# A change to a kernel

A Trainium2 kernel in raw Bass. Each change is traced through the code before it is run; then its result is given, and at the end why.

## The inputs

The reference program's inputs, by name, type and shape:

~~~text
L0_attn_hidden_states: float32 [2, 512, 512]
L0_attn_in_proj_w: float32 [18560, 512]
L0_attn_conv_w: float32 [10240, 1, 4]
L0_attn_conv_b: float32 [10240]
L0_attn_dt_bias: float32 [128]
L0_attn_D: float32 [128]
L0_attn_norm_w: float32 [8192]
L0_attn_out_proj_w: float32 [512, 8192]
L0_ffn_W_q: int32 [512, 512]
L0_ffn_scales: float32 [512, 8]
L0_ffn_zeros: float32 [512, 8]
L0_ffn_mask: int32 [512, 512]
L0_ffn_scale2: float32 [512, 1]
L0_ffn_bias: float32 [512]
L1_attn_Wq: float32 [4096, 512]
L1_attn_Wk: float32 [1024, 512]
L1_attn_Wv: float32 [1024, 512]
L1_attn_Wo: float32 [512, 4096]
L1_ffn_gate_wq: int32 [1376, 512]
L1_ffn_up_wq: int32 [1376, 512]
L1_ffn_down_wq: int32 [512, 1376]
L1_ffn_gate_scale: float32 [1376]
L1_ffn_up_scale: float32 [1376]
L1_ffn_down_scale: float32 [512]
~~~

## The kernel

This version passes the check below. Parts that the changes do not touch are left out, as marked.

~~~python
from collections import namedtuple
from contextlib import ExitStack
import concourse.bass as bass
from concourse import mybir
F32 = mybir.dt.float32
F16 = mybir.dt.float16
BF16 = mybir.dt.bfloat16
I32 = mybir.dt.int32
ALU = mybir.AluOpType
ACT = mybir.ActivationFunctionType
AX = mybir.AxisListType
P = 128
HS = 512
KT = HS // P
NB = 2
T = 512
TOK = NB * T
TT = TOK // P
CH = T // P
NG = 8
# ... lines 21 to 30 left out
def rest(words):
    return words.bitcast(F16)[..., 0::2]
# ... lines 33 to 35 left out
    def sb(self, name, shape, dt=F32, ctx=None):
        return (ctx or self.ctx).enter_context(self.nc.sbuf_tensor(name, shape, dt))
    def sem(self, name):
        return self.ctx.enter_context(self.nc.semaphore(name))
def product(nc, out, lhs, rhs, first, last, skip=False):
    nc.tensor.matmul(out, lhs[0], rhs[0], start=first, stop=False, skip_group_check=skip)
# ... lines 42 to 45 left out
def tile_at(g, m):
    if isinstance(g, int) and not 0 <= 16 * g + m <= LAST_TILE:
        return None
    gg, mm = g + m // 16, m % 16
    return Tile(g * 16 + m, gg, mm // 8, mm % 8, gg * 2 + mm // 8)
def is_last_unit(t):
    return isinstance(t.u, int) and t.u == NG * NB - 1
CONV_X = [0, 1, 2, 4, 5, 7, 8, 9]
CONV_B, CONV_C = 3, 6
def conv_of_slot(s, kind):
    if kind == "x":
        return s.u * 10 + (5 + (s.i if is_last_unit(s) else CONV_X[s.i]))
    return s.u * 10 + (5 + (CONV_B if kind == "B" else CONV_C))
# ... lines 59 to 71 left out
def wait(eng, sem, value):
    if not (isinstance(value, int) and value <= 0):
        eng.wait_ge(sem, value)
class Scan:
    def __init__(self, k, io, aw, ctx):
        self.k, self.nc, self.io = k, k.nc, io
        def sb(name, shape, dt=F32):
            return k.sb(name, shape, dt, ctx)
# ... lines 80 to 83 left out
        self.wo_lo = [sb(f"wolo{i}", [P, HS], F16) for i in range(XT)]
# ... lines 85 to 95 left out
        S = k.sem
# ... lines 97 to 102 left out
        self.step = S("step")
        self.wx_ok, self.wz_ok, self.wo_ok, self.wo_lead = S("wx_ok"), S("wz_ok"), S("wo_ok"), S("wo_lead")
        self.xp_ready, self.tap_done, self.conv_step, self.xc_done = S("xp_ready"), S("tap_done"), S("conv_step"), S("xc_done")
    def hold(self, sp, sem, value):
        sp.wait_ge(sem, value)
        sp.sem_inc(self.step, 1)
    def load_bc(self, sp, g, j):
        sp.dma_start(self.wx[j][:], self.io["w_xbc"][bass.ds(g, 1), j].squeeze(0)).then_inc(self.wbc_in[j], 16)
    def load_wx(self, sp, g, i):
        if not (isinstance(g, int) and g == 0):
# ... lines 113 to 117 left out
    def load_wo(self, sp, g, i):
        if not (isinstance(g, int) and g * XT + i < 2):
# ... lines 120 to 127 left out
    def load_ecs(self, sp, t):
        j = t.i % 4
        if not (isinstance(t.n, int) and t.n < 2):
# ... lines 131 to 151 left out
    def project(self, w, b, bank, sem):
        k, x = self.k, slice(b * T, (b + 1) * T)
        for kt in range(KT):
            mm = product(self.nc, k.bank[bank][:, :], (lead(w[:, kt]), rest(w[:, kt])), (k.xhi[:, kt, x], k.xlo[:, kt, x]),
                         kt == 0, kt == KT - 1)
        mm.then_inc(sem, 1)
    def tap(self, act, q, bank, dst, g, b, j):
        act.wait_ge(self.xp_ready, q + 1)
        self.nc.scalar.activation(dst[:], self.k.bank[bank][:, :], ACT.Identity, scale=self.taps[:, bass.ds(g, 1), b, j, 3:4].squeeze(1),
                                  bias=self.taps[:, bass.ds(g, 1), b, j, 4:5].squeeze(1)).then_inc(self.tap_done, 1)
# ... lines 162 to 172 left out
def setup(k, io, sc):
    nc = k.nc
    with ExitStack() as tmp:
# ... lines 176 to 197 left out
        first = [(0, 0, sc.xcB), (1, 1, sc.xcC[0]), (2, 2, sc.xc[0]), (3, 3, sc.xc[1]), (4, 6, sc.xc[2])]
        def tokens(b):
            return slice(b * T, (b + 1) * T)
        with nc.Block() as block:
# ... lines 202 to 242 left out
            def _(pe):
                pe.wait_ge(dt_in, 16 * 2)
                for b in range(NB):
                    for kt in range(KT):
                        if b == 0:
                            pe.wait_ge(hid_in[kt], 16)
                        elif kt == 0:
# ... lines 250 to 252 left out
                def project(q):
                    tile, bank, _ = first[q]
                    pe.wait_ge(sc.wx_ok, tile + 1)
                    sc.project(sc.wx[tile], 0, bank, sc.xp_ready)
# ... lines 257 to 276 left out
                project(0)
                project(1)
                turn_table(0)
                turn_table(1)
                project(2)
                turn_table(2)
                project(3)
                turn_table(3)
                project(4)
# ... lines 286 to 288 left out
            def _(act):
# ... lines 290 to 295 left out
                def exp_of(b):
                    act.wait_ge(v, 6 * b + NEG)
                    nc.scalar.activation(t1[:, tokens(b)], t1[:, tokens(b)], ACT.Exp).then_inc(a, 1)
                def log_of(b):
                    act.wait_ge(a, 5 * b + EXP)
                    nc.scalar.activation(t1[:, tokens(b)], t1[:, tokens(b)], ACT.Ln, bias=1.0).then_inc(a, 1)
                def decays(b):
                    act.wait_ge(v, 6 * b + CUM)
                    nc.scalar.activation(ecsT[:, tokens(b)], cs[:, tokens(b)], ACT.Exp).then_inc(a, 1)
                    for c in range(CH * b, CH * b + CH):
                        s = slice(c * P, (c + 1) * P)
                        last = nc.scalar.activation(wdecT[:, s], cs[:, s], ACT.Exp, scale=-1.0,
                                                    bias=cs[:, (c + 1) * P - 1:(c + 1) * P])
                    last.then_inc(a, 1)
                    nc.scalar.activation(cdT[:, CH * b:CH * b + CH], cs[:, b * T + P - 1:(b + 1) * T:P], ACT.Exp).then_inc(a, 1)
# ... lines 311 to 315 left out
                def tap(q):
                    tile, bank, dst = first[q]
# ... lines 318 to 339 left out
                for q in range(5):
                    sc.silu(act, q, first[q][2])
            @block.vector
            def _(dve):
# ... lines 344 to 371 left out
                def conv(q):
                    tile, bank, dst = first[q]
# ... lines 374 to 408 left out
class Linear:
    def __init__(self, k, io, sc, free, ctx):
# ... lines 411 to 419 left out
        self.mean16 = k.sb("mean16", [P, P], F16, ctx)
        self.sc_ones = sc.ones
        S = k.sem
# ... lines 423 to 463 left out
    def ones(self, act):
        self.nc.scalar.activation(self.mean16[:], self.sc_ones[:], ACT.Copy, scale=1.0 / P).then_inc(self.ones_ok, 1)
# ... lines 466 to 484 left out
def mixer(k, io, sc, aw):
    nc = k.nc
    with ExitStack() as tmp:
        def sb(name, shape, dt=F32):
            return k.sb(name, shape, dt, tmp)
        E = [sb(f"E{i}", [P, 2, CH, P]) for i in range(4)]
# ... lines 491 to 495 left out
        yhi = [sb(f"yhi{i}", [P, T], F16) for i in range(2)]
        ylo = [sb(f"ylo{i}", [P, T], F16) for i in range(2)]
# ... lines 498 to 504 left out
        S = k.sem
        y_ready, st_ready, xt_ready, z_ready = S("y_ready"), S("st_ready"), S("xt_ready"), S("z_ready")
        out_half, cb_ready, bt_ready, ss_ready = S("out_half"), S("cb_ready"), S("bt_ready"), S("ss_ready")
        clip_done, exp_done, sq_done, hi_done, gz_done, bt_done = S("clip_done"), S("exp_done"), S("sq_done"), S("hi_done"), S("gz_done"), S("bt_done")
# ... lines 509 to 513 left out
        def slots(eng, first, slot):
            first()
# ... lines 516 to 530 left out
        def bank_SS(units, b):
            return Y if isinstance(units, int) and units == NG * NB else k.bank[ring_bank(b, USE_SS)]
        def next_unit(s):
            return None if is_last_unit(s) else Tile(s.u * 8 + 8, s.g + s.b, 1 - s.b, 0, s.u + 1)
        with nc.Block() as block:
            @block.sync
            def _(sp):
                def first():
# ... lines 539 to 587 left out
                def slot(g, m):
                    s = tile_at(g, m)
                    more = not (isinstance(s.g, int) and s.g == NG - 1)
# ... lines 591 to 617 left out
                slots(sp, first, slot)
            @block.tensor
            def _(pe):
# ... lines 621 to 641 left out
                def turn_x(g, m):
                    t = tile_at(g, m)
                    pe.wait_ge(sc.xc_done, conv_of_tile(g, m) + 1)
                    wait(pe, s_step, 3 * t.n)
# ... lines 646 to 648 left out
                def gate(t):
                    pe.wait_ge(sc.wz_ok, t.g * XT + (t.i + 1))
                    wait(pe, y_done, t.n)
                    sc.project(sc.wz[t.i], t.b, 2, z_ready)
# ... lines 653 to 684 left out
                def first():
# ... lines 686 to 711 left out
                def slot(g, m):
# ... lines 713 to 716 left out
                    if s.i == 0 and not (isinstance(s.u, int) and s.u == 0):
# ... lines 718 to 720 left out
                    if t:
                        free_bank(s)
                        pe.wait_ge(sc.wx_ok, t.g * CT + (t.i + 3))
                        sc.project(sc.wx[2 + t.i], t.b, ring_bank(s.b, x_use(s)), sc.xp_ready)
# ... lines 725 to 731 left out
                    if nu and s.i == 2:
                        pe.wait_ge(sc.conv_step, 3 * (conv_of_slot(s, "B") - 2) + 3)
                        pe.wait_ge(sc.wx_ok, nu.g * CT + 1)
                        sc.project(sc.wx[0], nu.b, ring_bank(s.b, USE_B), sc.xp_ready)
                    if nu and s.i == 4:
                        pe.wait_ge(sc.conv_step, 3 * (conv_of_slot(s, "C") - 2) + 3)
                        pe.wait_ge(sc.wx_ok, nu.g * CT + 2)
                        sc.project(sc.wx[1], nu.b, ring_bank(s.b, USE_C), sc.xp_ready)
# ... lines 740 to 746 left out
                slots(pe, first, slot)
# ... lines 748 to 777 left out
            def _(act):
                def decays(t):
                    act.wait_ge(sc.csr_in[t.i % 2], (t.g * 8 + (t.b * 4 + t.i // 2 + 1)) * 16)
                    for h in range(2):
                        for c in range(CH):
                            ins = nc.scalar.activation(E[t.i % 4][:, h, c], sc.csr[t.i % 2][:, h, c * P:(c + 1) * P], ACT.Relu,
                                                       scale=-1.0, bias=head(sc.cst, t, c, h))
                    ins.then_inc(clip_done, 1)
                def exps(t):
                    act.wait_ge(clip_done, t.n + 1)
                    nc.scalar.activation(E[t.i % 4][:], E[t.i % 4][:], ACT.Exp, scale=-1.0).then_inc(exp_done, 1)
# ... lines 789 to 793 left out
                def leading(t):
                    nc.scalar.activation(yhi[t.i % 2][:], u[t.i % 2][:], ACT.Copy, scale=chan(sc.nw, t)).then_inc(hi_done, 1)
# ... lines 796 to 801 left out
                def first():
                    decays(tile_at(0, 0))
                    decays(tile_at(0, 1))
                    exps(tile_at(0, 0))
# ... lines 806 to 808 left out
                def slot(g, m):
                    s = tile_at(g, m)
                    if m % 2 == 0:
                        for d in (1, 2):
                            if tile_at(g, m + d):
                                exps(tile_at(g, m + d))
# ... lines 815 to 819 left out
                    if t:
                        q = conv_of_slot(s, "x")
                        wait(act, y_done, s.n)
# ... lines 823 to 856 left out
                slots(act, first, slot)
# ... lines 858 to 879 left out
            def _(dve):
                def masked(t):
                    dve.wait_ge(exp_done, t.n + 1)
# ... lines 883 to 914 left out
                def add_output(units, b, half):
                    if half == 0:
                        dve.wait_ge(rstd_done, units)
                        dve.wait_ge(sc.resid_in, 16)
                    dve.wait_ge(out_half, units * 16 - (1 - half))
                    for c in (2 * half, 2 * half + 1):
                        add_chunk(b, c)
                def first():
# ... lines 923 to 928 left out
                    masked(tile_at(0, 0))
                    turned_x(tile_at(0, 1))
                def slot(g, m):
                    s, n1, n2, n3 = (tile_at(g, m + d) for d in range(4))
                    nu = next_unit(s)
                    ended = s.i == 0 and not (isinstance(s.u, int) and s.u == 0)
# ... lines 935 to 941 left out
                    if n1:
                        state(n1, 1)
                        state(n1, 2)
                        masked(n1)
                    if ended:
                        mean_square(s.u, s.b)
                    def taps(kind, dst, t, j, behind=(None, None)):
                        q = conv_of_slot(s, kind)
                        bank = ring_bank(s.b, x_use(s) if kind == "x" else USE_B if kind == "B" else USE_C)
# ... lines 951 to 970 left out
                    if ended:
                        for half in range(2):
                            add_output(s.u, 1 - s.b, half)
# ... lines 974 to 994 left out
                slots(dve, first, slot)
# ... lines 996 to 1021 left out
            def _(pool):
# ... lines 1023 to 1032 left out
                def accumulate(t):
# ... lines 1034 to 1037 left out
                    wait(pool, acc_done, t.n)
# ... lines 1039 to 1042 left out
                def first():
# ... lines 1044 to 1046 left out
                def slot(g, m):
                    s, mm = tile_at(g, m), m % 16
                    more = not (isinstance(s.g, int) and s.g == NG - 1)
# ... lines 1050 to 1054 left out
                    if s.i == 0 and not (isinstance(s.u, int) and s.u == 0):
# ... lines 1056 to 1096 left out
                slots(pool, first, slot)
# ... lines 1098 to 1106 left out
class LayerNorm:
    def __init__(self, k, name):
# ... lines 1109 to 1113 left out
        S = k.sem
        self.stats_done, self.aggr_done, self.var_eps = S(name + "stats_done"), S(name + "aggr_done"), S(name + "var_eps")
        self.rstd_done, self.shift_done, self.normed = S(name + "rstd"), S(name + "shift"), S(name + "normed")
        self.turned, self.hi, self.lo = S(name + "turned"), S(name + "hi"), S(name + "lo")
# ... lines 1118 to 1125 left out
    def remainder(self, dve, t, bank, e):
        dve.wait_ge(self.turned, e + 1)
# ... lines 1128 to 1137 left out
        self.nc.gpsimd.tensor_tensor(rstd, rstd, self.k.mhalf[:], ALU.pow).then_inc(self.rstd_done, 1)
        pool.wait_ge(self.rstd_done, e + 1)
        self.nc.gpsimd.tensor_scalar(self.shift[:, one], self.mv[:, e % TT, 0:1], rstd, -1.0,
                                     ALU.mult, ALU.mult).then_inc(self.shift_done, 1)
    def normalise(self, act, t, e):
        act.wait_ge(self.shift_done, e + 1)
        self.nc.scalar.activation(self.k.resid[:, t], self.k.resid[:, t], ACT.Identity, scale=self.rstd[:, e % TT:e % TT + 1],
                                  bias=self.shift[:, e % TT:e % TT + 1]).then_inc(self.normed, 1)
    def leading(self, act, t, bank, e):
        act.wait_ge(self.turned, e + 1)
        self.nc.scalar.copy(self.k.xhi[:, :, t * P:(t + 1) * P],
                            bank[:, :].rearrange("p (i t) -> p i t", t=P)).then_inc(self.hi, 1)
    def turn(self, pe, t, bank, e):
        pe.wait_ge(self.normed, e + 1)
        for i in range(KT):
            mm = self.nc.tensor.transpose(bank[:, i * P:(i + 1) * P], self.k.resid[:, t, i * P:(i + 1) * P], self.k.ident[:])
        mm.then_inc(self.turned, 1)
# ... lines 1155 to 1164 stand in the diff
    def __init__(self, k, io, ctx):
        self.k, self.nc, self.io = k, k.nc, io
        def sb(name, shape, dt=F32):
            return k.sb(name, shape, dt, ctx)
        self.wq, self.wkv = [sb("wq0", [P, KT, HS])], [sb("wkv0", [P, KT, 2 * P])]
        self.cos, self.sin, self.mask = sb("cos", [P, T]), sb("sin", [P, T]), sb("causal", [P, P])
        S = k.sem
        self.tabs_in, self.w_in, self.wo_in = S("tabs_in"), [S(f"aw_in{i}") for i in range(2)], [S(f"awo_in{i}") for i in range(2)]
        self.w_ok = S("aw_ok")
    def other_buffers(self, ctx):
        def sb(name, shape):
            return self.k.sb(name, shape, F32, ctx)
        self.wq.append(sb("wq1", [P, KT, HS]))
        self.wkv.append(sb("wkv1", [P, KT, 2 * P]))
        self.wo = [sb(f"awo{i}", [P, QH, HS]) for i in range(2)]
    def load_kv(self, sp, g, s):
# ... lines 1181 to 1191 left out
    def split(self, s, i):
        w = self.wkv[s][:] if i == 0 else (self.wq if i < 3 else self.wo)[s][:, 0:2] if i % 2 else (self.wq if i < 3 else self.wo)[s][:, 2:4]
        self.nc.gpsimd.tensor_tensor(rest(w), w, lead(w), ALU.subtract).then_inc(self.w_ok, 1)
# ... lines 1195 to 1198 left out
        pool.wait_ge(self.w_in[0], 32)
        self.split(0, 1)
        self.split(0, 2)
    def split_first_wo(self, pool):
        pool.wait_ge(self.wo_in[0], 16)
        self.split(0, 3)
        self.split(0, 4)
def attention(k, io, aw):
    nc = k.nc
    with ExitStack() as tmp:
        def sb(name, shape, dt=F32):
            return k.sb(name, shape, dt, tmp)
        wq, wkv, wo = aw.wq, aw.wkv, aw.wo
        cos, sin = aw.cos, aw.sin
        tabs_in, w_in, wo_in, w_ok = aw.tabs_in, aw.w_in, aw.wo_in, aw.w_ok
        kT = sb("kT", [P, T])
# ... lines 1215 to 1226 stand in the diff
        sums = [sb(f"sums{i}", [P, CH]) for i in range(2)]
        rsum = [sb(f"rsum{i}", [P, CH]) for i in range(2)]
        S = k.sem
        proj_ready, sc_ready, pt_in, pv_ready = S("aproj_ready"), S("sc_ready"), S("pt_in"), S("pv_ready")
        proj_free, q_mul, k_mul = S("aproj_free"), S("q_mul"), S("k_mul")
        q_ok, k_ok = S("q_ok"), S("k_ok")
# ... lines 1233 to 1239 stand in the diff
            return (g * NB + b) * QH + h
        def is_last(g, b):
            return isinstance(g, int) and g == NG - 1 and b == NB - 1
        def unit_after(g, b):
            return (g, 1) if b == 0 else (g + 1, 0)
        def later(g, b, h, d):
            if h + d < QH:
                return g, b, h + d
            return None if is_last(g, b) else (*unit_after(g, b), h + d - QH)
        def ring_uses(g, b, h):
            uses = [("q", later(g, b, h, 3))] if later(g, b, h, 3) else []
            if h == 1 and not is_last(g, b):
                uses += [("k", unit_after(g, b)), ("v", unit_after(g, b))]
            if not (isinstance(g, int) and g == 0 and b == 0):
                uses += [("o", h)]
# ... lines 1255 to 1270 stand in the diff
                body(s, s, 0)
            with eng.Fori(1, NG // 2 - 1) as p:
                for s in range(2):
                    body(p * 2 + s, s, p)
            for s in range(2):
                body(NG - 2 + s, s, NG // 2 - 1)
        with nc.Block() as block:
            @block.sync
            def _(sp):
# ... lines 1280 to 1289 stand in the diff
                turn(0, 0)
                def body(g, s, p):
                    for b in range(NB):
                        for h in range(QH):
                            n = item(g, b, h)
                            if later(g, b, h, 1):
                                turn(n + 1, h + 1)
                            if isinstance(g, int) and g < 2:
                                load_swiglu(k, io, sp, n)
                            if b == 0 and h == QH - 1 and not (isinstance(g, int) and g in (0, NG - 1)):
                                sp.wait_ge(proj_ready, ring(g, 0, QH - 1, 1)[0] + 1)
                                aw.load_wo(sp, g + 1, 1 - s)
                            if b == 1 and h == 0 and not (isinstance(g, int) and g >= NG - 2):
                                sp.wait_ge(proj_ready, ring(g, 1, 0, 0)[0] + 1)
                                aw.load(sp, g + 2, s)
                pairs(sp, body)
            @block.tensor
            def _(pe):
                def project(kind, bank, s, b, h):
                    x = slice(b * T, (b + 1) * T)
                    if kind in "qk":
                        for kt in range(KT):
                            w = wq[s][:, kt, h * P:(h + 1) * P] if kind == "q" else wkv[s][:, kt, 0:P]
                            mm = product(nc, bank[:, :], (lead(w), rest(w)), (k.xhi[:, kt, x], k.xlo[:, kt, x]),
                                         kt == 0, kt == KT - 1)
                    else:
                        for t in range(CH):
                            x = slice(b * T + t * P, b * T + (t + 1) * P)
                            for kt in range(KT):
                                w = wkv[s][:, kt, P:2 * P]
# ... lines 1320 to 1344 stand in the diff
                        x = slice(t * P, (t + 1) * P)
                        w = wo[s][:, h]
                        mm = product(nc, bank[:, :], (ohi[b][:, h, x], olo[b][:, h, x]), (lead(w), rest(w)),
                                     h == 0, h == QH - 1)
                    mm.then_inc(proj_ready, 1)
                pe.wait_ge(w_ok, 1)
                for i, (kind, h) in enumerate((("k", 0), ("v", 0), ("q", 0), ("q", 1), ("q", 2))):
# ... lines 1352 to 1391 stand in the diff
                        ln.turn(pe, 2, k.bank[4], N + 2)
                    if t == 1:
                        pe.wait_ge(ln.lo, N + 1)
                        ln.turn(pe, 3, k.bank[2], N + 3)
                    if t == 3:
                        pe.wait_ge(ln.lo, N + 2)
                        ln.turn(pe, 4, k.bank[3], N + 4)
                pe.wait_ge(ln.lo, N + 3)
                ln.turn(pe, 5, k.bank[4], N + 5)
            @block.scalar
# ... lines 1402 to 1420 stand in the diff
                    nc.scalar.copy(qhi[h % 4][:], qT[h % 2][:]).then_inc(q_hi, 1)
                def leading_k(u, b):
                    act.wait_ge(k_ok, u + 1)
                    nc.scalar.copy(khi[b][:], kT[:]).then_inc(kv_hi, 1)
                def leading_v(u, b, ahead, bank):
# ... lines 1426 to 1432 stand in the diff
                leading_q(2, 2)
                leading_p(0, 0)
                exps(1, 1)
                def body(g, s, p):
                    for b in range(NB):
                        for h in range(QH):
                            n = item(g, b, h)
                            if later(g, b, h, 1):
# ... lines 1441 to 1454 stand in the diff
                                ln.leading(act, h - 2, k.bank[h], N + h - 2)
                pairs(act, body)
                for t, bank in ((2, 4), (3, 2), (4, 3), (5, 4)):
                    if t < 5:
                        ln.normalise(act, t + 1, N + t + 1)
                    ln.leading(act, t, k.bank[bank], N + t)
            @block.vector
            def _(dve):
                def rotate(dst, rot, bank, sem, before):
                    nc.vector.tensor_tensor(dst[:], bank[:, :], cos[:], ALU.mult).then_inc(sem, 1)
                    nc.vector.tensor_tensor(rot[0:64], bank[64:P, :], sin[0:64], ALU.mult).then_inc(sem, 1)
                    nc.vector.tensor_tensor(rot[64:P], bank[0:64, :], sin[64:P], ALU.mult).then_inc(sem, 1)
                    dve.wait_ge(sem, before + 3)
                    dve.sem_inc(proj_free, 1)
                def serve(kind, ahead, bank, n, u, b, h):
                    dve.wait_ge(proj_ready, ahead + 1)
                    if kind == "k" and not (isinstance(u, int) and u == 0):
                        dve.wait_ge(k_lo, u)
                    if kind == "q":
                        rotate(qT[h % 2], qrot[h % 2], bank, q_mul, 3 * n)
                    elif kind == "k":
                        rotate(kT, krot, bank, k_mul, 3 * u)
                    else:
                        dve.wait_ge(kv_hi, 2 * u + 2)
                        nc.vector.tensor_tensor(vlo[b][:], bank[:, :].rearrange("p (t d) -> p t d", d=P), vhi[b][:],
                                                ALU.subtract).then_inc(v_lo, 1)
                        dve.wait_ge(v_lo, u + 1)
# ... lines 1482 to 1495 stand in the diff
                    dve.wait_ge(exp_done, n + 1)
# ... lines 1497 to 1509 stand in the diff
                    nc.vector.tensor_tensor(tile, bank[:, :], tile, ALU.add).then_inc(added, 1)
                    dve.wait_ge(added, u * CH + (t + 1))
# ... lines 1512 to 1527 stand in the diff
                            n = item(g, b, h)
# ... lines 1529 to 1562 stand in the diff
            @block.gpsimd
            def _(pool):
                def add_k(u, b):
                    pool.wait_ge(k_mul, 3 * u + 3)
                    nc.gpsimd.tensor_tensor(kT[:], kT[:], krot[:], ALU.add).then_inc(k_ok, 1)
                def add_q(n, h):
                    pool.wait_ge(q_mul, 3 * n + 3)
                    nc.gpsimd.tensor_tensor(qT[h % 2][:], qT[h % 2][:], qrot[h % 2][:], ALU.add).then_inc(q_ok, 1)
                def rest_of_q(n, h):
                    pool.wait_ge(q_hi, n + 1)
                    nc.gpsimd.tensor_tensor(qlo[h % 4][:], qT[h % 2][:], qhi[h % 4][:], ALU.subtract).then_inc(q_lo, 1)
                def rest_of_k(u, b):
                    pool.wait_ge(kv_hi, 2 * u + 1)
                    nc.gpsimd.tensor_tensor(klo[b][:], kT[:], khi[b][:], ALU.subtract).then_inc(k_lo, 1)
                add_k(0, 0)
                add_q(0, 0)
                rest_of_k(0, 0)
# ... lines 1580 to 1584 left out
                def body(g, s, p):
                    for b in range(NB):
                        for h in range(QH):
                            n = item(g, b, h)
                            if is_last(g, b) and h >= 1:
                                ln.scale_and_shift(pool, h - 1, N + h - 1)
                            if later(g, b, h, 2):
# ... lines 1592 to 1594 left out
                            if later(g, b, h, 3):
# ... lines 1596 to 1598 left out
                            i = (None, None, 0, 1, 2, None, 3, 4)[QH * b + h]
# ... lines 1600 to 1605 left out
                            if isinstance(g, int) and g >= NG - 2:
                                convert_swiglu(k, pool, item(g, b, h) - item(NG - 2, 0, 0))
# ... lines 1608 to 1615 left out
def load_swiglu(k, io, sp, n):
# ... lines 1617 to 1619 left out
    elif n < 2 * KT + 5:
        t = (n - 2 * KT) * 2
        sp.dma_start(k.di[:, t:t + 2], io["down_w"][t * P:(t + 2) * P].rearrange("(t p) n -> p t n", p=P)).then_inc(k.ffn_in, 16)
    elif n == 2 * KT + 5:
        sp.dma_start(k.di[0:LAST, IT - 1], io["down_w"][(IT - 1) * P:INTER]).then_inc(k.ffn_in, 16)
    elif n == 2 * KT + 6:
# ... lines 1626 to 1628 left out
FFN_STEPS = 4 * QH
def convert_swiglu(k, pool, step):
    if step == 0:
        pool.wait_ge(k.ffn_in, 16 * FFN_LOADS)
    j = step // 2
    if step % 2 == 0:
# ... lines 1635 to 1640 left out
def swiglu(k, io, out):
    nc = k.nc
    with ExitStack() as tmp:
        def sb(name, shape, dt=F32):
            return k.sb(name, shape, dt, tmp)
# ... lines 1646 to 1648 left out
        hhi = [sb(f"hhi{i}", [P, T], F16) for i in range(2)]
        hlo = [sb(f"hlo{i}", [P, T], F16) for i in range(2)]
        add = [sb(f"down{i}", [P, HS]) for i in range(CH)]
        ln = k.norms[0]
        S = k.sem
# ... lines 1654 to 1668 left out
        with nc.Block() as block:
# ... lines 1670 to 1677 left out
            def _(pe):
                def gate_up(n, b, i, parity, rows):
                    x = slice(b * T, (b + 1) * T)
                    q = par(b, parity)
                    if isinstance(n, int) and n == 0:
                        pe.wait_ge(gu_ok, KT)
                    if not (isinstance(n, int) and n < 2):
# ... lines 1685 to 1690 left out
                    if isinstance(n, int) and n == 0:
                        pe.wait_ge(gu_ok, 2 * KT)
                    if not (isinstance(n, int) and n < 2):
# ... lines 1694 to 1699 left out
                def down(n, b, i, parity, rows, first, last):
                    q = par(b, parity)
                    if b == 0 and first:
# ... lines 1703 to 1706 left out
                    for t in range(CH):
                        if first and b:
# ... lines 1709 to 1711 left out
                        nc.tensor.matmul(k.bank[4 + t][:, :], hhi[q][0:rows, x], w, start=first, stop=False,
# ... lines 1713 to 1717 left out
                def body(n, b, i, parity, rows, first, last):
                    if b and first:
                        pe.wait_ge(ln.lo, LAST_NORM)
                    gate_up(n, b, i, parity, rows)
                    if first and b == 0:
                        for t in (6, 7):
                            ln.turn(pe, t, k.bank[t], THIRD_NORM + t)
                    if first:
                        if b:
                            down(n - 1, b - 1, IT - 1, (IT - 1) % 2, LAST, False, True)
                    else:
                        down(n - 1, b, i - 1, 1 - parity, P, isinstance(i, int) and i == 1, False)
# ... lines 1730 to 1732 left out
            def _(act):
                act.wait_ge(k.ffn_in, 16 * FFN_LOADS)
                def body(n, b, i, parity, rows, first, last):
                    q = par(b, parity)
                    if first and b == 0:
# ... lines 1738 to 1740 left out
                    if not (isinstance(n, int) and n < 2):
                        act.wait_ge(h_done, n - 1)
                    nc.scalar.activation(th[q][0:rows], k.bank[q][0:rows, :], ACT.Silu,
                                         scale=k.gs[0:rows, bass.ds(i, 1)]).then_inc(silu_done, 1)
                    act.wait_ge(h_done, n + 1)
                    nc.scalar.copy(hhi[q][0:rows], h[q][0:rows]).then_inc(hi_done, 1)
                    if first and b == 0:
# ... lines 1748 to 1756 left out
            def _(dve):
# ... lines 1758 to 1763 left out
                def body(n, b, i, parity, rows, first, last):
# ... lines 1765 to 1769 left out
                    if first and b == 0:
# ... lines 1771 to 1775 left out
                    def scale(t):
# ... lines 1777 to 1785 left out
                    if last and b == 0:
                        for t in range(CH):
                            scale(t)
                    if last and b:
                        for t in range(CH):
                            scale(t)
# ... lines 1792 to 1794 left out
                    elif last:
                        for t in range(CH):
                            add_down(t)
                    if b and isinstance(i, int) and i == 1:
# ... lines 1799 to 1803 left out
            def _(pool):
                for t in (6, 7):
                    ln.scale_and_shift(pool, t, THIRD_NORM + t)
                def body(n, b, i, parity, rows, first, last):
# ... lines 1808 to 1816 left out
def program(nc, io, out):
    with ExitStack() as ctx:
        k = Core(nc, ctx)
        k.bank = [ctx.enter_context(nc.psum_tensor(f"bank{i}", [P, 512], F32)) for i in range(8)]
        k.resid = k.sb("resid", [P, TT, HS])
        k.xhi = k.sb("xhi", [P, KT, TOK], F16)
        k.xlo = k.sb("xlo", [P, KT, TOK], F16)
# ... lines 1824 to 1902 left out
def kernel(**inputs):
# ... lines 1904 to 1908 left out
    for name, a in layouts({n: np.asarray(a) for n, a in inputs.items()}).items():
        a = np.ascontiguousarray(a)
        arrays["in_" + name] = a
        io[name] = nc.dram_tensor("in_" + name, a.shape, mybir.dt.from_np(a.dtype), kind="ExternalInput").ap()
    for name in ("cs_rows", "ecs_rows"):
        io[name] = nc.dram_tensor(name, (NG, HPG, TOK), F32, kind="Internal").ap()
    out = nc.dram_tensor("out", (NB, T, HS), F32, kind="ExternalOutput").ap()
    program(nc, io, out.rearrange("b (c p) n -> p (b c) n", p=P))
    return run_bass_kernel_spmd(nc, [arrays], core_ids=[0]).results[0]["out"]
~~~

## The check

Each version is built for the chip and then run in the instruction-level simulator with its race detector on. The run must end, and the outputs must be finite and agree with the reference within bounds. A version can fail by a data race, a semaphore race, a deadlock, NaN or inf, wrong values, a read of memory that it has not written, or a refusal by the build. The simulator fills memory that was never written with NaN and refuses most reads of bytes that still belong to an earlier tile. The race detector takes semaphore waits and drains, with what follows from them, as order. Queue order serves between TensorE's matmuls and transposes, except in the row-tile case below; on another engine it does not order a compute instruction's write after an earlier compute instruction's read, whatever the distance. It also counts as data races, when nothing orders them, two engines on one PSUM bank and 32-partition quadrant, reads included; two matmuls from different row tiles of one tiling mode into one bank and quadrant; and two Pool instructions in which different Q7 cores both read or both write the same 16 partitions, the cores being counted from each operand's start partition. A wait on an engine's compute instruction covers its earlier compute instructions. Most reads of SBUF or PSUM bytes last written under another tensor's name are refused, padding included.

## Change 1, to the kernel above

~~~diff
--- before.py
+++ after.py
@@ -1155,10 +1155,9 @@
 THIRD_NORM, LAST_NORM = TT, 2 * TT
 QH = 4
 SCALE = float(P) ** -0.5
-P_OFF = [896, 1024, 512, 0]
-S_AT = [(3, 384), (4, 0), (3, 0), (2, 0)]
 P_BLOCKS = 20
-RING = (0, 1, 5, 6)
+S_AT = [[(3, 384), (4, 0), (3, 0), (2, 0)], [(6, 384), (4, 256), (6, 0), (5, 0)]]
+HALVED = (1, 3, 2, 0)
 W_PIECES = 5
 P_SCALE = 1024.0
 class AttentionWeights:
@@ -1215,12 +1214,11 @@
         qT = [sb(f"qT{i}", [P, T]) for i in range(2)]
         qrot = [sb(f"qrot{i}", [P, T]) for i in range(2)]
         krot = sb("krot", [P, T])
-        pr = sb("probs", [P, 1280])
         qhi, qlo = ([sb(f"q{n}{i}", [P, T], F16) for i in range(4)] for n in ("hi", "lo"))
         khi, klo = ([sb(f"k{n}{i}", [P, T], F16) for i in range(NB)] for n in ("hi", "lo"))
         vhi, vlo = ([sb(f"v{n}{i}", [P, CH, P], F16) for i in range(NB)] for n in ("hi", "lo"))
         ph = [sb(f"phalves{i}", [P, P_BLOCKS * P], F16) for i in range(2)]
-        pt = sb("pturned", [P, P_BLOCKS, P], F16)
+        pt = [sb(f"pturned{i}", [P, P_BLOCKS, P], F16) for i in range(2)]
         ohi, olo = ([sb(f"o{n}{i}", [P, QH, T], F16) for i in range(NB)] for n in ("hi", "lo"))
         mx = [sb(f"mx{i}", [P, CH]) for i in range(2)]
         nmx = [sb(f"nmx{i}", [P, CH]) for i in range(2)]
@@ -1233,7 +1231,7 @@
         max_done, nmax_done, exp_done, scaled, rsum_done = S("max_done"), S("nmax_done"), S("aexp_done"), S("sums_scaled"), S("rsum_done")
         masked = S("amasked")
         q_hi, q_lo, kv_hi, k_lo, v_lo = S("q_hi"), S("q_lo"), S("kv_hi"), S("k_lo"), S("v_lo")
-        p_hi, p_lo, step = S("p_hi"), S("p_lo"), S("att_step")
+        p_hi, p_lo, p_lo1, step = S("p_hi"), S("p_lo"), S("p_lo1"), S("att_step")
         ohi_done, pv_free, added = S("ohi_done"), S("pv_free"), S("att_added")
         ln, N = k.norms[0], THIRD_NORM
         def item(g, b, h):
@@ -1255,16 +1253,19 @@
             return uses
         def leading_blocks(h, i):
             return ph[h % 2][:].rearrange("p (b t) -> p b t", t=P)[:, i + 1:6 * i + 2:5, :]
-        def probs(i):
-            return pr[:, P_OFF[i]:P_OFF[i] + (i + 1) * P].rearrange("p (b t) -> p b t", t=P)
+        def scores_at(h, i):
+            bank, at = S_AT[h % 2][i]
+            return k.bank[bank][:, at:at + (i + 1) * P]
+        def probs(h, i):
+            return scores_at(h, i).rearrange("p (b t) -> p b t", t=P)
         PRO = 5
         def ring(g, b, h, i):
             ahead = sum(len(ring_uses(g, b, x)) for x in range(h)) + i
             if not (isinstance(g, int) and g == 0 and b == 0):
                 ahead -= QH
-            return (g * NB + b) * 10 + (PRO + ahead), k.bank[RING[(b * 10 + PRO + ahead) % 4]]
+            return (g * NB + b) * 10 + (PRO + ahead), k.bank[(PRO + ahead) % 2]
         def ring_free(pe, ahead):
-            wait(pe, proj_free, ahead - 3)
+            wait(pe, proj_free, ahead - 1)
         LAST_OUT = (NG * NB - 1) * 10 + (PRO - QH) + 5
         def pairs(eng, body):
             for s in range(2):
@@ -1280,10 +1281,10 @@
                 def turn(n, h):
                     sp.wait_ge(p_lo, n + 1)
                     sp.sem_inc(step, 1)
-                    if not (isinstance(n, int) and n == 0):
-                        sp.wait_ge(pv_ready, n)
+                    if not (isinstance(n, int) and n < 2):
+                        sp.wait_ge(pv_ready, n - 1)
                         sp.sem_inc(step, 1)
-                    sp.dma_start_transpose(out=pt[:], in_=ph[h % 2][:]).then_inc(pt_in, 16)
+                    sp.dma_start_transpose(out=pt[h % 2][:], in_=ph[h % 2][:]).then_inc(pt_in, 16)
                 aw.load_wo(sp, 0, 0)
                 aw.load(sp, 1, 1)
                 aw.load_wo(sp, 1, 1)
@@ -1320,25 +1321,25 @@
                                 mm = product(nc, bank[:, t * P:(t + 1) * P], (k.xhi[:, kt, x], k.xlo[:, kt, x]),
                                              (lead(w), rest(w)), kt == 0, kt == KT - 1)
                     mm.then_inc(proj_ready, 1)
-                def scores(n, g, b, h, first=False):
+                def scores(n, g, b, h):
                     pe.wait_ge(q_lo, n + 1)
                     pe.wait_ge(k_lo, (g * NB + b) + 1)
-                    if not first:
-                        pe.wait_ge(exp_done, n)
+                    wait(pe, p_lo, n - 1)
                     for i in (3, 2, 0, 1):
-                        bank, at = S_AT[i]
-                        out = k.bank[bank][:, at:at + (i + 1) * P]
+                        if i == 1:
+                            wait(pe, p_lo1, n)
+                        out = scores_at(h, i)
                         q, ks = slice(i * P, (i + 1) * P), slice(0, (i + 1) * P)
                         mm = product(nc, out, (qhi[h % 4][:, q], qlo[h % 4][:, q]), (khi[b][:, ks], klo[b][:, ks]), True, True)
                     mm.then_inc(sc_ready, 1)
-                def attend(n, g, b):
+                def attend(n, g, b, h):
                     pe.wait_ge(pv_free, n + 1)
                     pe.wait_ge(v_lo, (g * NB + b) + 1)
                     pe.wait_ge(pt_in, 16 * n + 16)
                     for j in range(CH):
                         out = k.bank[7][:, j * P:T].rearrange("p (i t) -> p i t", t=P)
                         mm = product(nc, out, (vhi[b][:, j], vlo[b][:, j]),
-                                     (pt[:, 6 * j + 1:5 * j + 5], pt[:, 6 * j:16 + j:5]), j == 0, j == CH - 1)
+                                     (pt[h % 2][:, 6 * j + 1:5 * j + 5], pt[h % 2][:, 6 * j:16 + j:5]), j == 0, j == CH - 1)
                     mm.then_inc(pv_ready, 1)
                 def output(b, bank, s, t):
                     for h in range(QH):
@@ -1352,40 +1353,39 @@
                     if i >= 2:
                         pe.wait_ge(w_ok, 3)
                     ring_free(pe, i)
-                    project(kind, k.bank[RING[i % 4]], 0, 0, h)
-                scores(0, 0, 0, 0, first=True)
+                    project(kind, k.bank[i % 2], 0, 0, h)
+                scores(0, 0, 0, 0)
                 scores(1, 0, 0, 1)
                 def body(g, s, p):
                     for b in range(NB):
                         for h in range(QH):
                             n = item(g, b, h)
-                            uses = ring_uses(g, b, h)
-                            for i, (kind, what) in enumerate(uses):
+                            for i, (kind, what) in enumerate(ring_uses(g, b, h)):
                                 ahead, bank = ring(g, b, h, i)
+                                ring_free(pe, ahead)
                                 if kind == "o":
-                                    continue
-                                ring_free(pe, ahead)
-                                gg, bb = what[0], what[1]
-                                pe.wait_ge(w_ok, W_PIECES * gg + (3 if kind == "q" else 1))
-                                project(kind, bank, s if b == 0 or bb == 1 else 1 - s, bb, what[2] if kind == "q" else 0)
-                            m = later(g, b, h, 2)
-                            if m:
-                                scores(item(*m), *m)
-                            attend(n, g, b)
-                            for i, (kind, what) in enumerate(uses):
-                                if kind == "o":
-                                    ahead, bank = ring(g, b, h, i)
-                                    ring_free(pe, ahead)
                                     if what == 0:
+                                        pe.wait_ge(pv_free, n + 1)
                                         pe.wait_ge(w_ok, W_PIECES * (g + b))
                                     output(1 - b, bank, s if b else 1 - s, what)
+                                else:
+                                    gg, bb = what[0], what[1]
+                                    pe.wait_ge(w_ok, W_PIECES * gg + (3 if kind == "q" else 1))
+                                    project(kind, bank, s if b == 0 or bb == 1 else 1 - s, bb, what[2] if kind == "q" else 0)
+                                if kind == "q":
+                                    m = later(g, b, h, 2)
+                                    scores(item(*m), *m)
+                            m = later(g, b, h, 2)
+                            if m and not later(g, b, h, 3):
+                                scores(item(*m), *m)
+                            attend(n, g, b, h)
                             if is_last(g, b) and h >= 2:
-                                pe.wait_ge(exp_done, NG * NB * QH)
+                                pe.wait_ge(p_lo, NG * NB * QH - 1)
                                 ln.turn(pe, h - 2, k.bank[h], N + h - 2)
                 pairs(pe, body)
                 pe.wait_ge(pv_free, NG * NB * QH + 1)
                 for t in range(CH):
-                    ahead, bank = LAST_OUT + t, k.bank[RING[(LAST_OUT + t) % 4]]
+                    ahead, bank = LAST_OUT + t, k.bank[(LAST_OUT + t) % 2]
                     ring_free(pe, ahead)
                     output(1, bank, (NG - 1) % 2, t)
                     if t == 0:
@@ -1402,19 +1402,16 @@
             def _(act):
                 def exps(n, h):
                     act.wait_ge(nmax_done, n + 1)
-                    wait(act, p_lo, n)
                     for i in (3, 2, 0, 1):
-                        bank, at = S_AT[i]
-                        ins = nc.scalar.activation(pr[:, P_OFF[i]:P_OFF[i] + (i + 1) * P], k.bank[bank][:, at:at + (i + 1) * P],
-                                                   ACT.Exp, bias=nmx[h % 2][:, i:i + 1], scale=SCALE,
+                        ins = nc.scalar.activation(scores_at(h, i), scores_at(h, i), ACT.Exp, bias=nmx[h % 2][:, i:i + 1], scale=SCALE,
                                                    accum_out=sums[h % 2][:, i:i + 1])
                     ins.then_inc(exp_done, 1)
                 def leading_p(n, h):
                     act.wait_ge(exp_done, n + 1)
                     act.wait_ge(rsum_done, n + 1)
                     wait(act, pt_in, 16 * n - 16)
-                    for i in range(CH):
-                        nc.scalar.activation(leading_blocks(h, i), probs(i), ACT.Copy,
+                    for i in HALVED:
+                        nc.scalar.activation(leading_blocks(h, i), probs(h, i), ACT.Copy,
                                              scale=rsum[h % 2][:, i:i + 1]).then_inc(p_hi, 1)
                 def leading_q(n, h):
                     act.wait_ge(q_ok, n + 1)
@@ -1426,7 +1423,7 @@
                     act.wait_ge(proj_ready, ahead + 1)
                     nc.scalar.copy(vhi[b][:], bank[:, :].rearrange("p (t d) -> p t d", d=P)).then_inc(kv_hi, 1)
                 leading_k(0, 0)
-                leading_v(0, 0, 1, k.bank[RING[1]])
+                leading_v(0, 0, 1, k.bank[1])
                 leading_q(0, 0)
                 leading_q(1, 1)
                 exps(0, 0)
@@ -1441,14 +1438,14 @@
                                 leading_p(n + 1, h + 1)
                             if later(g, b, h, 3):
                                 leading_q(n + 3, h + 3)
+                            if later(g, b, h, 2):
+                                exps(n + 2, h + 2)
                             if h == 1 and not is_last(g, b):
                                 leading_k(g * NB + b + 1, 1 - b)
                                 leading_v(g * NB + b + 1, 1 - b, *ring(g, b, h, 2))
                             act.wait_ge(pv_ready, n + 1)
                             nc.scalar.activation(ohi[b][:, h], k.bank[7][:, :], ACT.Copy,
                                                  scale=1.0 / P_SCALE).then_inc(ohi_done, 1)
-                            if later(g, b, h, 2):
-                                exps(n + 2, h + 2)
                             if is_last(g, b) and h >= 1:
                                 ln.normalise(act, h - 1, N + h - 1)
                             if is_last(g, b) and h >= 2:
@@ -1482,14 +1479,13 @@
                         dve.sem_inc(proj_free, 1)
                 def maxima(n, h):
                     dve.wait_ge(sc_ready, n + 1)
-                    for i, (bank, at, blocks) in enumerate(((2, 3 * P, 1), (3, 2 * P, 2), (4, P, 1))):
-                        x = k.bank[bank][:, at:at + blocks * P].rearrange("p (b t) -> p b t", t=P)
+                    for i, blocks in ((3, 1), (2, 2), (1, 1)):
+                        bank, at = S_AT[h % 2][i]
+                        x = k.bank[bank][:, at + i * P:at + (i + blocks) * P].rearrange("p (b t) -> p b t", t=P)
                         nc.vector.tensor_tensor(x, x, aw.mask[:].unsqueeze(1).to_broadcast([P, blocks, P]), ALU.add).then_inc(masked, 1)
                     for i in (3, 2, 0, 1):
-                        bank, at = S_AT[i]
-                        dve.wait_ge(masked, 3 * n + (1, 3, 2, 2)[(3, 1, 2, 0).index(i)])
-                        nc.vector.tensor_reduce(mx[h % 2][:, i:i + 1], k.bank[bank][:, at:at + (i + 1) * P], AX.X,
-                                                ALU.max).then_inc(max_done, 1)
+                        dve.wait_ge(masked, 3 * n + (2, 3, 2, 1)[i])
+                        nc.vector.tensor_reduce(mx[h % 2][:, i:i + 1], scores_at(h, i), AX.X, ALU.max).then_inc(max_done, 1)
                     dve.wait_ge(max_done, 4 * n + 4)
                     nc.vector.tensor_scalar(nmx[h % 2][:], mx[h % 2][:], -SCALE, None, ALU.mult).then_inc(nmax_done, 1)
                 def scales(n, h):
@@ -1497,13 +1493,13 @@
                     nc.vector.tensor_scalar(sums[h % 2][:], sums[h % 2][:], 1.0 / P_SCALE, None, ALU.mult).then_inc(scaled, 1)
                     dve.wait_ge(scaled, n + 1)
                     nc.vector.reciprocal(rsum[h % 2][:], sums[h % 2][:]).then_inc(rsum_done, 1)
-                def rest_of_p(n, h):
-                    for i in range(CH):
-                        dve.wait_ge(p_hi, 4 * n + i + 1)
+                def rest_of_p(n, h, first):
+                    for i in HALVED[:1] if first else HALVED[1:]:
+                        dve.wait_ge(p_hi, 4 * n + (4, 1, 4, 2)[i])
                         out = ph[h % 2][:, 5 * i * P:(6 * i + 1) * P].rearrange("p (b t) -> p b t", t=P)
-                        ins = nc.vector.scalar_tensor_tensor(out=out, in0=probs(i), scalar=rsum[h % 2][:, i:i + 1],
+                        ins = nc.vector.scalar_tensor_tensor(out=out, in0=probs(h, i), scalar=rsum[h % 2][:, i:i + 1],
                                                              in1=leading_blocks(h, i), op0=ALU.mult, op1=ALU.subtract)
-                    ins.then_inc(p_lo, 1)
+                    ins.then_inc(p_lo1 if first else p_lo, 1)
                 def add_output(b, ahead, bank, t, u):
                     dve.wait_ge(proj_ready, ahead + 1)
                     tile = k.resid[:, CH * b + t]
@@ -1512,16 +1508,17 @@
                     dve.sem_inc(proj_free, 1)
                 dve.sem_inc(pv_free, 1)
                 dve.wait_ge(tabs_in, 48)
-                serve("k", 0, k.bank[RING[0]], 0, 0, 0, 0)
-                serve("v", 1, k.bank[RING[1]], 0, 0, 0, 0)
+                serve("k", 0, k.bank[0], 0, 0, 0, 0)
+                serve("v", 1, k.bank[1], 0, 0, 0, 0)
                 for h in range(3):
                     if h == 2:
                         dve.wait_ge(q_lo, 1)
-                    serve("q", 2 + h, k.bank[RING[(2 + h) % 4]], h, 0, 0, h)
+                    serve("q", 2 + h, k.bank[h % 2], h, 0, 0, h)
                 maxima(0, 0)
                 scales(0, 0)
-                rest_of_p(0, 0)
+                rest_of_p(0, 0, True)
                 maxima(1, 1)
+                rest_of_p(0, 0, False)
                 def body(g, s, p):
                     for b in range(NB):
                         for h in range(QH):
@@ -1529,34 +1526,33 @@
                             uses = ring_uses(g, b, h)
                             if later(g, b, h, 1):
                                 scales(n + 1, h + 1)
+                                rest_of_p(n + 1, h + 1, True)
                             for i, (kind, what) in enumerate(uses):
                                 ahead, bank = ring(g, b, h, i)
                                 if kind == "q":
                                     dve.wait_ge(q_lo, n + 2)
                                     serve(kind, ahead, bank, n + 3, 0, what[1], what[2])
+                            if later(g, b, h, 2):
+                                maxima(n + 2, h + 2)
                             if later(g, b, h, 1):
-                                rest_of_p(n + 1, h + 1)
+                                rest_of_p(n + 1, h + 1, False)
                             for i, (kind, what) in enumerate(uses):
                                 ahead, bank = ring(g, b, h, i)
                                 if kind in "kv":
                                     serve(kind, ahead, bank, 0, g * NB + b + 1, what[1], 0)
-                            if later(g, b, h, 2):
-                                maxima(n + 2, h + 2)
+                                elif kind == "o":
+                                    add_output(1 - b, ahead, bank, what, g * NB + b - 1)
                             dve.wait_ge(ohi_done, n + 1)
                             nc.vector.scalar_tensor_tensor(out=olo[b][:, h], in0=k.bank[7][:, :], scalar=1.0 / P_SCALE,
                                                            in1=ohi[b][:, h], op0=ALU.mult,
                                                            op1=ALU.subtract).then_inc(pv_free, 1)
-                            for i, (kind, what) in enumerate(uses):
-                                if kind == "o":
-                                    ahead, bank = ring(g, b, h, i)
-                                    add_output(1 - b, ahead, bank, what, g * NB + b - 1)
                             if is_last(g, b):
                                 ln.moments(dve, h, N + h)
                                 if h >= 2:
                                     ln.remainder(dve, h - 2, k.bank[h], N + h - 2)
                 pairs(dve, body)
                 for t in range(CH):
-                    add_output(1, LAST_OUT + t, k.bank[RING[(LAST_OUT + t) % 4]], t, NG * NB - 1)
+                    add_output(1, LAST_OUT + t, k.bank[(LAST_OUT + t) % 2], t, NG * NB - 1)
                     if t < 2:
                         ln.moments(dve, CH + t, N + CH + t)
                     ln.remainder(dve, 2 + t, k.bank[(4, 2, 3, 4)[t]], N + 2 + t)
~~~

### Trace

1. The hunks, in order.
 - Constants: `P_OFF` and `RING` go. `S_AT` gets a row per parity: even h uses banks 2, 3 and 4[0:256]; odd h uses 5, 6 and 4[256:512]. `HALVED = (1, 3, 2, 0)` is new.
 - Buffers: `pr` goes and `pt` becomes two tiles.
 - Semaphores: `p_lo1` is added.
 - Helpers: `probs` now reads PSUM. The ring uses banks 0 and 1, with `ring_free` at `ahead - 1`.
 - SP: `turn` waits for `pv_ready` at n - 1 instead of n.
 - PE: `scores` waits on `p_lo` and `p_lo1`. Projections, scores and outputs precede `attend`. The final turn waits on `p_lo`.
 - ACT: `exps` works in place in PSUM and moves ahead of `leading_k`.
 - DVE: `maxima` takes its parity, `rest_of_p` is split, and the outputs move.

2. Space. `pr` was 1280 x 4 = 5120 bytes per partition. The second `pt` is 20 x 128 x 2 = 5120 bytes, so the total is unchanged.

3. Operands. `exps` writes fp32 to PSUM, which is legal for ScalarE. `rest_of_p` has one PSUM tensor input, `probs(h, i)`, beside an SBUF one. The Trainium skill's PSUM page allows VectorE at most one PSUM tensor input, so this holds.

4. Mask columns. For odd h, (i=3, 1 block) is bank 5 at 384, (2, 2) is bank 6 at 256..512, covering i=2's diagonal and i=0's block, and (1, 1) is bank 4 at 256 + 128 = 384. The waits `(2, 3, 2, 1)[i]` give 1 for i=3, 2 for i=2 and i=0, and 3 for i=1, which matches the masking order.

5. Does bank 4, shared by both parities, collide? Before i=1, `scores(n)` does `wait(pe, p_lo1, n)`, so `rest_of_p(n-1, ..., True)` is finished, and that waited for `p_hi` at 4(n-1)+1, the ACT copy of i=1. For n=1 the value is 1, supplied by `rest_of_p(0, 0, True)`, issued before `maxima(1, 1)`. For n=63 it is 63. Both readers have left the bank before PE writes it, and a bit-clearing start harms no open group.

6. Do ACT and DVE meet in another bank? ACT halves blocks in the order 1, 3, 2, 0. DVE reads i=1 at count 4n+1 while ACT may be in bank 2 or 5, and reads i=3 at 4n+2 while ACT is in bank 3 or 6. It reads i=2 and i=0 only at 4n+4, after ACT has finished both in their shared bank. `exps(n+2)` uses the opposite parity to the remaining `rest_of_p(n+1)` work. No same-bank pair is left unordered here.

7. Reuse of the score banks: `wait(pe, p_lo, n - 1)` means item n-2 is fully split. The chain also covers `sums`, `rsum`, `mx` and `nmx`: scores(n+2) follow `p_lo` n+1, maxima follow scores, and exps follow maxima.

8. Can the two-bank ring hang? Prologue projections 0..4 use banks 0,1,0,1,0, and DVE names `k.bank[0]`, `k.bank[1]`, `k.bank[h % 2]`. At h=1, PE issues q, scores(n+2), k, v, o; DVE serves q, maxima(n+2), the rest of p, then k, v, o. ACT does `exps(n+2)` before `leading_k` and `leading_v`, and those exps need only scores issued before k. PE's `p_lo1` need at n+2 is met by DVE before it waits for q. The printed orders advance.

9. Ring indices: each unit adds 10, an even number, so `(PRO + ahead) % 2` is sound for a symbolic g. In the last unit q is 151, the outputs are 152..155, and `LAST_OUT` is 156.

10. The final turns: at h=2 and h=3, banks 2 and 3 were last used by item 62, and `p_lo` >= 63 means item 62 has been split. Bank 4 is turned only after `pv_free` >= 65, after item 63. Closed.

11. Is `pt` itself overwritten early? `turn(n)` waits for `pv_ready` >= n-1, so attend(n-2), the last reader of `pt[n % 2]`, is done. The buffer is safe if the semaphore is reliable.

12. Is `pt_in` still unambiguous? Every transpose does `.then_inc(pt_in, 16)` on the one semaphore. Formerly `pv_ready` >= n before transpose n implied attend(n-1), which had waited for `pt_in` >= 16n. Thus all earlier transposes had landed and one was in flight at a time. Now `pv_ready` >= n-1 only covers transpose n-2.

13. Does the other wait, `p_lo` >= n+1, cover transpose n-1? `p_lo` for item n follows `rest_of_p(n)`, which follows `leading_p(n)`, which waits for `pt_in` >= 16n-16, meaning transposes 0..n-2. ACT's earlier `pv_ready` waits reach n-1 in body n-2, before `leading_p(n)` in body n-1; again transpose n-2. DVE's `maxima(n+1)` precedes the second half but needs scores(n+1), whose `p_lo` wait is n; these precede attend(n-1) on PE. No path includes completion of transpose n-1.

14. First trips. `turn(0)` needs `p_lo` 1. `turn(1)` has n < 2 and skips the `pv_ready` wait; it needs only `p_lo` 2, produced by `leading_p(1)` (`pt_in` >= 0) and `rest_of_p(1)`. Transposes 0 and 1 may therefore be in flight together. `attend(0)` waits for `pt_in` >= 16, and `leading_p(2)` also waits for 16 before rewriting `ph[0]`. Either transfer's increments can contribute to that 16. A middle trip, n=20, has transposes 19 and 20 open while attend(19) waits for 320; the last, n=63, has 62 and 63 open against 1008.

15. Does one SP queue make this safe? The Trainium skill's DMA page says that completion is not FIFO per issuing engine, and that two in-flight DMAs sharing one semaphore can let an intermediate wait pass before the first has landed. It asks for one semaphore per in-flight slot. `pt` was doubled while `pt_in` stayed single. The step increments on SP order nothing about completion.

16. Forecast. Bank sharing, ring, indices, legality and space close. The open point is `pt_in`: waits at intermediate totals that increments of two unordered transposes can meet, from items 0 and 1 onward. The unordered `pt` read and `ph` rewrite follow from it. A semaphore race is the likeliest first report; a pass remains possible should the detector count transposes of one queue as completing in order.

Verdict before the run: it fails with a semaphore race (chance of passing: 24 in 100).

### Result

The version failed with a semaphore race.

~~~text
SemaphoreRace: SP (I-9293) increments semaphore 212:pt_in from 16 to 32 and is not ordered after PE (I-9836)'s wait for it >= 16, which can be met by SP (I-9290) (incremented it to 16) and also by this update: on hardware the wait may pass after either.
~~~

## Trying a fix

Steps 12 to 15 found this fault. SP's I-9293, the second transpose, takes `pt_in` from 16 to 32 unordered after I-9290's increment to 16 and after PE's wait >= 16 (I-9836), the wait in `attend(0)`. The relaxed line is `sp.wait_ge(pv_ready, n - 1)`. A wait in `turn` for `pt_in` >= 16n also covers `leading_p` and adds no semaphore.

~~~diff
--- before.py
+++ after.py
@@ -1282,4 +1282,7 @@
                     sp.wait_ge(p_lo, n + 1)
                     sp.sem_inc(step, 1)
+                    if not (isinstance(n, int) and n == 0):
+                        sp.wait_ge(pt_in, 16 * n)
+                        sp.sem_inc(step, 1)
                     if not (isinstance(n, int) and n < 2):
                         sp.wait_ge(pv_ready, n - 1)
~~~

Transpose n now starts only after transposes 0..n-1 have delivered 16n, so its increments follow those counted by `attend(n-1)` and `leading_p(n+1)`. The awaited transpose is already issued and needs no later engine work, so no cycle arises. Both `pt` tiles remain, and a transpose still need not await the preceding `attend`. Buffer space and semaphore count stay the same. The remaining risk is a second fault among the reordered PSUM accesses. Chance of passing: 77 in 100.

The patched version passed the check.

The pass bears out the cause. `sp.wait_ge(pt_in, 16 * n)` cures the fault but adds more order than separate semaphores would: both `pt` tiles stay, while two transposes can no longer be in flight together, and SP's later loads queue behind the wait. The line quoted before the patch is not the one that matters at n = 1, the case in the report: there the changed guard `n < 2` skips the `pv_ready` wait altogether. The patched version was not run on a chip.

## Why change 1 failed

For a wait for at least a count, a later increment is safe when it is ordered after the wait, or after the increments that the wait counted. Before the change, `sp.wait_ge(pv_ready, n)` gave the first kind of order, since attend(n-1) had already waited for `16 * n`.

The deciding rule is in the Trainium skill's DMA page: completion is not FIFO per issuing engine, and two in-flight DMAs sharing one semaphore can let an intermediate wait pass before the first has landed. That page measured stale data from a shared semaphore on trn2, so a chip is exposed too; this kernel was not run there.

The trace in hindsight. The forecast was right. Steps 12 to 14 decided it and hold: `pv_ready` no longer keeps a single transpose in flight, and the first trip leaves transposes 0 and 1 open together.

The doubt left in step 16, whether the detector counts transposes of one queue as completing in order, is settled: it does not. The patched version keeps the shared bank 4, the two-bank ring and the in-place exps, so the closures of steps 5 to 10 stand in the check.

To carry over. When a buffer filled by DMA is doubled and the wait that kept one transfer in flight is relaxed, check that each slot has its own completion semaphore whose waits count only that slot's transfers. On a shared one, check for each wait that every transfer it does not count is ordered after that wait, or after the transfers that it counts have landed.
